# A change to a kernel

A Trainium2 kernel in raw Bass. Each change is traced through the code before it is run; then its result is given, and at the end why.

## The inputs

From the reference program:

~~~python
kernel_name = 'mk_seq_postln_d2_jaxref_r8_61a16f'
~~~

The reference program's inputs, by name, type and shape:

~~~text
L0_attn_hidden_states: float32 [4, 1024, 128]
L0_attn_Wq: float32 [128, 128]
L0_attn_Wk: float32 [128, 128]
L0_attn_Wv: float32 [128, 128]
L0_attn_conv_q: float32 [128, 4]
L0_attn_conv_k: float32 [128, 4]
L0_attn_conv_v: float32 [128, 4]
L0_attn_Wb: float32 [4, 128]
L0_attn_Wmix: float32 [4, 128]
L0_attn_norm_w: float32 [32]
L0_attn_Wo: float32 [128, 128]
L0_ffn_router_w: float32 [8, 128]
L0_ffn_w1: float32 [8, 256, 128]
L0_ffn_w2: float32 [8, 128, 256]
L1_attn_a_param: float32 [128]
L1_attn_w_in: float32 [8, 16, 16]
L1_attn_w_a: float32 [8, 16, 16]
L1_ffn_w1_w: float32 [512, 128]
L1_ffn_w1_s: float32 [512]
L1_ffn_w2_w: float32 [512, 128]
L1_ffn_w2_s: float32 [512]
L1_ffn_h1_w: float32 [512, 512]
L1_ffn_h1_s: float32 [512]
L1_ffn_h2_w: float32 [512, 512]
L1_ffn_h2_s: float32 [512]
L1_ffn_w3_w: float32 [128, 512]
L1_ffn_w3_s: float32 [128]
~~~

## The kernel

This version passes the check below. Parts that the changes do not touch are left out, as marked.

~~~python
from contextlib import ExitStack
import numpy as np
import concourse.bass as bass
import concourse.mybir as mybir
from concourse.alu_op_type import AluOpType as ALU
F32 = mybir.dt.float32
F32R = mybir.dt.float32r
U32 = mybir.dt.uint32
ACT = mybir.ActivationFunctionType
AX = mybir.AxisListType
B, L, D = 4, 1024, 128
NH, DK, C = 4, 32, 32
TOK = 128
NT = L // TOK
W = B * TOK
CN = TOK // C
CT = B * CN
NC = NT * CT
TAPS = 4
HALO = TAPS - 1
E, HID = 8, 256
HC = HID // 128
FF = 512
FC = FF // 128
LN_EPS, RMS_EPS, L2_EPS = 1e-5, 1e-5, 1e-6
WF = 2 * FF + 2 * FC * FF + FC * 128
WM = 2 * E * HID
WCH = WF // NT
SK, SQ, SV, SATT, SKT, SVT = range(6)
NPACK = 6
C_ID, C_MEAN, C_HEAD, C_CAUSAL, C_EYE, C_SEL = 0, 128, 256, 384, 416, 448
N_CONST = C_SEL + E
V_S1, V_S2, V_HS1, V_HS2, V_S3, V_NORM, V_AP = 0, 4, 8, 12, 16, 17, 18
V_EPS, V_L2E, N_VEC = 19, 20, 21
def build(nc, io):
    ctx = ExitStack()
    with ctx:
        top = [(nc.sbuf_base + 63) // 64 * 64]
        def cols(shape):
            n = 4
            for d in shape[1:]:
                n *= d
            return (n + 31) // 32 * 32
        def over(name, shape, dt, at):
            return nc.alloc_sbuf_tensor_at(name, shape, dt, offset=at)
        def sb(name, shape, dt=F32):
            at = top[0]
            top[0] += cols(shape)
            return over(name, shape, dt, at)
        def ps(name):
            return ctx.enter_context(nc.psum_tensor(name, [128, 512], F32))
        def sem(name):
            return ctx.enter_context(nc.semaphore(name))
# ... lines 54 to 75 left out
        a1, a2, a3, a4, a5, oT = (sb(n, [128, W]) for n in ("a1", "a2", "a3", "a4", "a5", "oT"))
        temps = top[0]
        m1, m2, m3, m4 = (sb(n, [128, W]) for n in ("m1", "m2", "m3", "m4"))
# ... lines 79 to 90 left out
        fah = sb("fah", [128, FC, W], F32R); fal = sb("fal", [128, FC, W], F32R)
        at_fb = top[0]
        fbh = sb("fbh", [128, FC, W], F32R); fbl = sb("fbl", [128, FC, W], F32R)
        at_wm = top[0]
        wmh = sb("wmh", [128, WM], F32R); wml = sb("wml", [128, WM], F32R)
        wfh = sb("wfh", [128, WF], F32R); wfl = sb("wfl", [128, WF], F32R)
# ... lines 97 to 110 left out
        bank = [ps(f"bank{i}") for i in range(8)]
        t1, t2, t3, t4, t5 = a1, a2, a3, a4, a5
        O_G, O_U, O_H1, O_H2, O_W3 = 0, FF, 2 * FF, 2 * FF + FC * FF, 2 * FF + 2 * FC * FF
        O_UP, O_DN = 0, E * HID
# ... lines 115 to 126 left out
        S = {n: sem(n) for n in names}
# ... lines 128 to 130 left out
        START = """beta_proj qkv_proj qkv_act sq_done ss_done rs_ln rs_act kq_done qn_done gram_done bt_ready beta_tmp
# ... lines 132 to 135 left out
        def after(name, n):
            return S[name], n + (1 if name in START else 0)
        block = ctx.enter_context(nc.Block())
        V, A, P, G = nc.vector, nc.scalar, nc.tensor, nc.gpsimd
        def rep(ap, axis, n):
            shape = list(ap.shape)
            shape[axis] = n
            return ap.broadcast_to(shape)
        def heads(n):
            return rep(cst[:, C_HEAD:C_HEAD + 128].rearrange("p (o h c) -> p o h c", o=1, h=NH), 1, n)
        def f32(ap):
            return ap.bitcast(F32)
        def by_seq(ap):
            return ap.rearrange("p (b n) -> p b n", b=B)
        LN_EXP = "natural_log_exp_and_others"
        def by_chunk(ap):
            return ap.rearrange("p (c i) -> p c i", c=CT)
        def schedule(eng, dense, tails):
            dense(None, 0, None)
            tails(None, None, 0, None)
            dense(0, 1, None)
            tails(None, 0, 1, None)
            dense(1, 2, None)
            tails(0, 1, 2, None)
            dense(2, 3, 0)
            with eng.Fori(2, NT - 2) as t:
                tails(t - 1, t, t + 1, t - 2)
                dense(t + 1, t + 2, t - 1)
            tails(NT - 3, NT - 2, NT - 1, NT - 4)
            dense(NT - 1, None, NT - 3)
            tails(NT - 2, NT - 1, None, NT - 3)
            dense(None, None, NT - 2)
            tails(NT - 1, None, None, NT - 2)
            dense(None, None, NT - 1)
            tails(None, None, None, NT - 1)
        @block.sync
        def _(sp):
            def load_x(t):
                sp.dma_start(xt[:, :, :], io["xh"][:, bass.ds(t * B, B), :]).then_inc(S["x_in"], 16)
            def load_tile(t):
                sp.wait_ge(*after("y1", t))
                load_x(t)
                sp.wait_ge(*after("o_ready", t))
                sp.dma_start(pk[:, :, 1:, :], io["pack"][:, bass.ds(t * CT, CT), :, :]).then_inc(S["pk_loaded"], 16)
                sp.dma_start(tb[:, :, :, :].rearrange("p b n c -> p (b n) c"),
                             io["tt"][:, bass.ds(t * CT, CT), :]).then_inc(S["tb_in"], 16)
            def store_out(t):
                sp.wait_ge(*after("x4", t + 1))
                sp.dma_start(io["out"][:, bass.ds(t * W, W)], f1[:, :]).then_inc(S["out_stored"], 16)
            sp.dma_start(cst[:, :], io["cst"]).then_inc(S["cst_in"], 16)
            sp.dma_start(wqkv[:, :, :], io["wqkv"]).then_inc(S["conv_in"], 16)
            sp.dma_start(conv[:, :, :, :], io["conv"]).then_inc(S["conv_in"], 16)
            sp.dma_start(vec[:, :], io["vec"]).then_inc(S["w_in"], 16)
            sp.dma_start(wsm[:, :, :], io["wsm"]).then_inc(S["w_in"], 16)
            sp.dma_start(wr[:, :], io["wr"]).then_inc(S["fw_in"], 16)
            sp.dma_start(iota[:, :], io["iota"]).then_inc(S["fw_in"], 16)
            load_x(0)
            with sp.Fori(0, NT) as t:
                sp.wait_ge(*after("ws_lo", t))
                sp.dma_start(ws[:, :], io["wf"][:, bass.ds(t * WCH, WCH)]).then_inc(S["ws_in"], 16)
                sp.wait_ge(*after("beta_proj", t + 1))
                sp.wait_ge(S["xt_ready"], t + 1)
                sp.dma_start(xt[:, :, :], io["xh"][:, bass.ds((t + 1) * B, B), :]).then_inc(S["x_in"], 16)
                sp.wait_ge(*after("gram_read", 2 * t + 2))
                sp.dma_start(io["pack"][:, bass.ds(t * CT, CT), :, :], pk[:, :, 1:, :]).then_inc(S["pk_stored"], 16)
            sp.wait_ge(*after("qkv_proj", 3 * NT))
            sp.dma_start(stg[:, :], io["wm"]).then_inc(S["wm_in"], 16)
            sp.wait_ge(S["tt_read"], 8)
            sp.dma_start(io["tt"], kkc[:, :, :]).then_inc(S["tt_stored"], 16)
            sp.wait_ge(S["tt_stored"], 16)
            sp.wait_ge(*after("pk_stored", 16 * NT))
            def dense(m, a, f):
                pass
            def tails(f, m, a, l):
                if a is not None and (not isinstance(a, int) or a < NT - 1):
                    load_tile(a + 1)
                if l is not None:
                    store_out(l)
            load_tile(0)
            schedule(sp, dense, tails)
            sp.wait_ge(*after("out_stored", 16 * NT))
        @block.tensor
        def _(pe):
            def mm(out, lhsT, rhs, start=True, stop=True, skip=False):
                return P.matmul(out, lhsT, rhs, start=start, stop=stop, skip_group_check=skip)
            def mm3(out, wh, wl, xh, xl, start=True, stop=True):
                mm(out, wh, xl, start=start, stop=False)
                mm(out, wl, xh, start=False, stop=False)
                return mm(out, wh, xh, start=False, stop=stop)
            def flat(ap):
                return ap.rearrange("p h c -> p (h c)")
            def project(t):
                pe.wait_ge(S["x_in"], 16 * t + 16)
                pe.wait_ge(*after("bt_ready", t))
                mm(by_seq(bank[3][:, :]), wsm[:, 0, :], xv).then_inc(S["beta_proj"], 1)
                pe.wait_ge(S["xt_ready"], t + 1)
                for m in range(3):
                    pe.wait_ge(*after("qkv_act", 3 * t + m))
                    for k in range(TAPS):
                        i = mm3(by_seq(bank[m][:, :]), wtaph[:, m, k, :], wtapl[:, m, k, :],
                                xth[:, :, k:k + TOK], xtl[:, :, k:k + TOK], start=k == 0, stop=k == TAPS - 1)
                    i.then_inc(S["qkv_proj"], 1)
            def squares(t):
                for m in range(2):
                    pe.wait_ge(*after("sq_done", 2 * t + m + 1))
                    pe.wait_ge(*after("rs_ln", 2 * t))
                    mm(bank[4 + m][:, :], head_w, [t1, t2][m][:, :]).then_inc(S["ss_done"], 1)
            def gram(t):
                for g in range(2):
                    pe.wait_ge(*after("qn_done", t + 1))
                    pe.wait_ge(*after("kexp_done", 2 * t + g + 1))
                    pe.wait_ge(*after("gram_read", 2 * t))
                    for c in range(8):
                        i = mm(bank[6 + g][:, c * 64:(c + 1) * 64], flat(spread[:, c, :, :]),
                               flat(pk[:, g * 8 + c, SK:SQ + 1, :]))
                    i.then_inc(S["gram_done"], 1)
# ... lines 252 to 280 left out
            pe.wait_ge(*after("ws_lo", NT))
            def mean_product(n, t, src, bk):
                pe.wait_ge(*after("y" + n, t + 1))
                mm(bank[bk][:, :], mean_w, src[:, :]).then_inc(S["mu" + n], 1)
            def var_product(n, t, src, bk):
                pe.wait_ge(S["sq" + n], t + 1)
                mm(bank[bk][:, :], mean_w, src[:, :]).then_inc(S["var" + n], 1)
            def delta_wu(t, n):
                pe.wait_ge(S["texp_ready"], CN * t + n + 1)
                pe.wait_ge(S["pk_loaded"], 16 * t + 16)
                pe.wait_ge(*after("wu_ready", CN * t + n))
                for b in range(B):
                    i = mm(bank[0][:, b * 64:(b + 1) * 64], flat(texp[:, n % 2, b, :, :]),
                           flat(pk[:, b * CN + n, SKT:SVT + 1, :]))
                i.then_inc(S["m2_done"], 1)
            def delta_attn(t, n):
                k = CN * t + n
                pe.wait_ge(*after("wu_ready", k + 1))
                pe.wait_ge(*after("qp_step", 2 * k))
                for b in range(B):
                    i = mm(bank[1][:, b * 64:(b + 1) * 64], flat(spread[:, 2 * b, :, :]),
                           flat(pk[:, b * CN + n, SATT:SKT + 1, :]))
                i.then_inc(S["m4_done"], 1)
                pe.wait_ge(*after("o_copied", k))
                for b in range(B):
                    mm(bank[2][:, b * 64:(b + 1) * 64], flat(spread[:, 2 * b + 1, :, :]),
                       flat(pk[:, b * CN + n, SATT:SKT + 1, :]), start=b == 0, stop=False, skip=True)
            def delta_state(t, n):
                k = CN * t + n
                pe.wait_ge(*after("qp_step", 2 * k + 2))
                pe.wait_ge(*after("s_ready", k))
                for b in range(B):
                    i = mm(bank[2][:, b * 64:(b + 1) * 64], flat(sexp[:, b, :, :]),
                           flat(qpc[:, b, :, :]), start=False, stop=b == B - 1, skip=True)
                i.then_inc(S["os_done"], 1)
            def up(t, e):
                pe.wait_ge(*after("x1", t + 1))
                for c in range(HC):
                    pe.wait_ge(*after("gelu_done", 3 * (E * t + e) - 1 + c if e else 3 * E * t))
                    o = O_UP + e * HID + c * 128
                    mm3(bank[4 + c][:, :], wmh[:, o:o + 128], wml[:, o:o + 128], x1h[:, :], x1l[:, :])\
                        .then_inc(S["up_done"], 1)
            def gate_rows(t, e):
                pe.wait_ge(*after("gt_ready", t + 1))
                pe.wait_ge(*after("gb_ready", E * t + e))
                mm(bank[7][:, :], sel[0:40, e:e + 1].broadcast_to([40, 128]), gtT[0:40, :]).then_inc(S["gbp_done"], 1)
            def down(t, e):
                pe.wait_ge(*after("lo0", E * t + e + 1))
                pe.wait_ge(*after("yg_ready", E * t + e))
                for c in range(HC):
                    if c == 1:
                        pe.wait_ge(*after("lo1", E * t + e + 1))
                    o, s = O_DN + (e * HC + c) * 128, (e % 2) * HC + c
                    i = mm3(bank[6][:, :], wmh[:, o:o + 128], wml[:, o:o + 128], fbh[:, s, :], fbl[:, s, :],
                            start=c == 0, stop=c == HC - 1)
                i.then_inc(S["dn_done"], 1)
            def dense(m, a, f):
# ... lines 338 to 341 left out
                for e in range(E):
# ... lines 343 to 353 left out
                    if a is not None and e == 4:
# ... lines 355 to 357 left out
                        mm(by_seq(bank[3][:, :]), wsm[:, 1, :], xv).then_inc(S["mixl_done"], 1)
                    if m is not None and e:
                        down(m, e - 1)
                    if a is not None and e % 2 and e < E - 1:
                        delta_wu(a, e // 2 + 1)
                    if f is not None and e == E - 1:
                        if a is not None:
                            pe.wait_ge(*after("mix_act", a + 1))
                        var_product("4", f, f2, 3)
                if m is not None:
                    down(m, E - 1)
            def output_product(f):
                for c in range(FC):
                    pe.wait_ge(S["f2_ready"], FC * f + c + 1)
                    w = O_W3 + c * 128
                    i = mm3(bank[6][:, :], wfh[:, w:w + 128], wfl[:, w:w + 128], fah[:, c, :], fal[:, c, :],
                            start=c == 0, stop=c == FC - 1)
                i.then_inc(S["w3_done"], 1)
            def glu(f, c):
                o = 4 + 2 * (c % 2)
                pe.wait_ge(*after("g_act", FC * f + max(c - 1, 0)))
                g, u = O_G + c * 128, O_U + c * 128
                mm3(bank[o][:, :], wfh[:, g:g + 128], wfl[:, g:g + 128], x3h[:, :], x3l[:, :]).then_inc(S["g_done"], 1)
                pe.wait_ge(*after("glu_f", FC * f + max(c - 1, 0)))
                mm3(bank[o + 1][:, :], wfh[:, u:u + 128], wfl[:, u:u + 128], x3h[:, :], x3l[:, :]).then_inc(S["u_done"], 1)
            def hidden(f, o, base, xh, xl, ready, done):
                for c in range(FC):
                    if o == 0:
                        pe.wait_ge(*(after(ready, FC * f + c + 1)))
                    w = base + c * FF + o * 128
                    i = mm3(bank[4 + o][:, :], wfh[:, w:w + 128], wfl[:, w:w + 128], xh[:, c, :], xl[:, c, :],
                            start=c == 0, stop=c == FC - 1)
                i.then_inc(S[done], 1)
            def tails(f, m, a, l):
                if f is not None:
                    last = f + 2 if m is not None else NT
                    pe.wait_ge(*after("x3_ready", f + 1))
                    pe.wait_ge(*after("gelu_done", 3 * E * last))
                    glu(f, 0)
                if m is not None:
                    mean_product("2", m, m1, 0)
                if f is not None:
                    pe.wait_ge(*after("y4", f))
# ... lines 401 to 403 left out
                if a is not None:
                    pe.wait_ge(S["osq_done"], a + 1)
                    pe.wait_ge(*after("o_copied", CN * a + CN))
                    mm(bank[2][:, :], head_w, a2[:, :]).then_inc(S["oss_done"], 1)
                if f is not None:
                    glu(f, 2)
                if m is not None:
                    var_product("2", m, m2, 1)
                if f is not None:
                    glu(f, 3)
                    pe.wait_ge(*after("g_act", FC * f + FC - 1))
                    hidden(f, 0, O_H1, fah, fal, "fa_ready", "h1_done")
                    pe.wait_ge(*after("g_act", FC * f + FC))
                if a is not None:
                    pe.wait_ge(S["og_done"], a + 1)
                    if l is not None:
                        pe.wait_ge(*after("rs4", 2 * l + 1))
                    mm(bank[3][:, :], wsm[:, 2, :], a3[:, :]).then_inc(S["wo_done"], 1)
                if m is not None:
                    pe.wait_ge(S["x2"], m + 1)
                    mm(bank[0][:, :], wsm[:, 3, :], x2[:, :]).then_inc(S["lru_proj"], 1)
                    mm(bank[1][:, :], wsm[:, 4, :], x2[:, :]).then_inc(S["lru_proj"], 1)
                if f is not None:
                    hidden(f, 1, O_H1, fah, fal, "fa_ready", "h1_done")
                if a is not None:
                    pe.wait_ge(S["ors_done"], 2 * a + 2)
                    mean_product("1", a, a1, 2)
                if f is not None:
                    hidden(f, 2, O_H1, fah, fal, "fa_ready", "h1_done")
                if a is not None:
                    var_product("1", a, a2, 3)
                if f is not None:
                    hidden(f, 3, O_H1, fah, fal, "fa_ready", "h1_done")
                if m is not None:
                    pe.wait_ge(S["lru_t"], 2 * m + 2)
                    mean_product("3", m, m1, 0)
                if f is not None:
                    hidden(f, 0, O_H2, fbh, fbl, "fb_ready", "h2_done")
                if a is not None:
                    pe.wait_ge(*after("x1", a + 1))
                    for b in range(B):
                        i = mm(bank[2][:, b * E:(b + 1) * E], x1[:, b * TOK:(b + 1) * TOK], wr[:, :])
                    i.then_inc(S["r_done"], 1)
                if m is not None:
                    var_product("3", m, m2, 1)
                if f is not None:
                    hidden(f, 1, O_H2, fbh, fbl, "fb_ready", "h2_done")
                    hidden(f, 2, O_H2, fbh, fbl, "fb_ready", "h2_done")
                if a is not None:
                    pe.wait_ge(S["gate_ready"], a + 1)
                    for b in range(B):
                        i = mm(bank[3][0:E, b * TOK:(b + 1) * TOK], gate[:, b, :], ident)
                    i.then_inc(S["gtp_done"], 1)
                if f is not None:
                    hidden(f, 3, O_H2, fbh, fbl, "fb_ready", "h2_done")
                    pe.wait_ge(S["h2_act"], FC * f + FC)
                if m is not None:
                    pe.wait_ge(*after("d3", m + 1))
                    pe.wait_ge(*after("rs3", 2 * m + 1))
            schedule(pe, dense, tails)
        @block.scalar
        def _(act):
            eps = vec[:, V_EPS:V_EPS + 1]
            l2e = vec[:, V_L2E:V_L2E + 1]
# ... lines 468 to 472 left out
            with act.Fori(0, NT) as t:
# ... lines 474 to 485 left out
                act.wait_ge(S["ws_in"], 16 * t + 16)
                A.activation(wfh[:, bass.ds(t * WCH, WCH)], ws[:, :], ACT.Copy).then_inc(S["ws_hi"], 1)
                for m in range(2):
                    act.wait_ge(*after("ss_done", 2 * t + m + 1))
# ... lines 490 to 500 left out
            for g in range(2):
                c = slice(g * WM // 2, (g + 1) * WM // 2)
                A.activation(wmh[:, c], stg[:, c], ACT.Copy).then_inc(S["wm_hi"], 1)
            def square(n, t, src, dst):
                act.wait_ge(*after("d" + n, t + 1) if n in "134" else (S["d" + n], t + 1))
                A.activation(dst[:, :], src[:, :], ACT.Square).then_inc(S["sq" + n], 1)
            def rstd_ln(n, t, bk, dst):
                act.wait_ge(S["var" + n], t + 1)
                A.activation(dst[:, :], bank[bk][:, :], ACT.Ln, bias=eps).then_inc(S["rs" + n], 1)
            def rstd_exp(n, t, dst):
                act.wait_ge(*after("rs" + n, 2 * t + 1) if n in "34" else (S["rs" + n], 2 * t + 1))
                A.activation(dst[:, :], dst[:, :], ACT.Exp, scale=-0.5).then_inc(S["rs" + n], 1)
            def dense(m, a, f):
                for e in range(E):
                    if m is not None:
# ... lines 516 to 522 left out
                        act.wait_ge(*after("dn_done", E * m + max(e - 1, 0)))
                        A.activation(fbh[:, s, :], bank[4][:, :], ACT.Gelu).then_inc(S["gelu_done"], 1)
                        act.wait_ge(S["up_done"], HC * k + 2)
                        act.wait_ge(*after("lo1", k))
# ... lines 527 to 538 left out
            def silu(f, c):
                act.wait_ge(S["g_done"], FC * f + c + 1)
                act.wait_ge(*after("glu_f", FC * f + max(c - 1, 0)))
                A.activation(gb[:, c % 2, :], bank[4 + 2 * (c % 2)][:, :], ACT.Silu,
                             scale=vec[:, V_S1 + c:V_S1 + c + 1]).then_inc(S["g_act"], 1)
            def gelu(f, o, done, acted, v, free, n):
                act.wait_ge(S[done], FC * f + o + 1 + (1 if done in START else 0))
                act.wait_ge(*after(free, n))
                A.activation(hf[:, o % 2, :], bank[4 + o][:, :], ACT.Gelu, scale=vec[:, v + o:v + o + 1])\
                    .then_inc(S[acted], 1)
            def gelu1(f, o):
                if o < 2:
                    gelu(f, o, "h1_done", "h1_act", V_HS1, "fa_ready", FC * f + 3 + o)
                else:
                    gelu(f, o, "h1_done", "h1_act", V_HS1, "fb_ready", FC * f + o - 1)
            def gelu2(f, o):
                if o < 2:
                    gelu(f, o, "h2_done", "h2_act", V_HS2, "fb_ready", FC * f + 3 + o)
                else:
                    gelu(f, o, "h2_done", "h2_act", V_HS2, "f2_ready", FC * f + o - 1)
            def tails(f, m, a, l):
                F_, M_, A_, L_ = f is not None, m is not None, a is not None, l is not None
                if F_:
                    act.wait_ge(*after("yg_ready", E * (f + 2 if M_ else NT)))
                    silu(f, 0)
                if A_:
                    act.wait_ge(*after("o_ready", a + 1))
                    A.activation(a2[:, :], a1[:, :], ACT.Square).then_inc(S["osq_done"], 1)
                if F_:
                    silu(f, 1)
                if M_:
                    square("2", m, m1, m2)
                if F_:
                    silu(f, 2)
                    silu(f, 3)
                if A_:
                    act.wait_ge(S["oss_done"], a + 1)
                    A.activation(a5[:, :], bank[2][:, :], ACT.Ln, scale=1.0 / DK, bias=eps).then_inc(S["ors_done"], 1)
                if L_:
                    rstd_ln("4", l, 3, f3)
                if M_:
                    rstd_ln("2", m, 1, m3)
                if A_:
                    act.wait_ge(S["ors_done"], 2 * a + 1)
                    A.activation(a5[:, :], a5[:, :], ACT.Exp, scale=-0.5).then_inc(S["ors_done"], 1)
                if M_:
                    rstd_exp("2", m, m3)
                if L_:
                    rstd_exp("4", l, f3)
                if F_:
                    gelu1(f, 0)
                if M_:
                    act.wait_ge(S["x2"], m + 1)
                    act.wait_ge(S["lru_proj"], 2 * m + 1)
                    A.activation(m1[:, :], bank[0][:, :], ACT.Tanh, scale=0.5).then_inc(S["lru_t"], 1)
                    act.wait_ge(S["lru_proj"], 2 * m + 2)
                    A.activation(m2[:, :], bank[1][:, :], ACT.Tanh, scale=0.5).then_inc(S["lru_t"], 1)
                if F_:
                    gelu1(f, 1)
                if A_ or M_:
                    A.preload_act_table_set(LN_EXP)
                if M_:
                    act.wait_ge(S["lru_t"], 2 * m + 2)
                    A.activation(m4[:, :], m2[:, :], ACT.Exp, scale=spv[:, 11:12], bias=spv[:, 11:12])\
                        .then_inc(S["lru_a"], 1)
                    A.activation(m3[:, :], m2[:, :], ACT.Exp, scale=spv[:, 10:11], bias=spv[:, 10:11])\
                        .then_inc(S["lru_a"], 1)
                    act.wait_ge(S["lru_m"], m + 1)
                    A.activation(m4[:, :], m4[:, :], ACT.Ln, scale=-1.0).then_inc(S["lru_l"], 1)
                    act.wait_ge(S["lru_l"], m + 1)
                    A.activation(m4[:, :], m4[:, :], ACT.Exp, scale=0.5).then_inc(S["lru_mult"], 1)
                if A_:
                    square("1", a, a1, a2)
                    rstd_ln("1", a, 3, a4)
                    rstd_exp("1", a, a4)
                if F_:
                    gelu1(f, 2)
                    gelu1(f, 3)
                if M_:
                    square("3", m, m1, m2)
                if F_:
                    gelu2(f, 0)
                if M_:
                    A.preload_act_table_set(LN_EXP)
                    rstd_ln("3", m, 1, m3)
                    rstd_exp("3", m, m3)
                if F_:
                    gelu2(f, 1)
                if A_:
                    act.wait_ge(S["tk3"], a + 1)
                    A.activation(gw[:, :, 0], gw[:, :, 1], ACT.Tanh, scale=0.5).then_inc(S["th_done"], 1)
                if F_:
                    gelu2(f, 2)
                    gelu2(f, 3)
            schedule(act, dense, tails)
        @block.gpsimd
        def _(pool):
            for name in START:
                pool.sem_inc(S[name], 1)
            pool.wait_ge(S["cst_in"], 16)
            pool.wait_ge(S["conv_in"], 32)
            G.tensor_tensor(wtap[:, :, :, :], rep(wqkv[:, :, :].rearrange("p m (o n) -> p m o n", o=1), 2, TAPS),
                            conv[:, :, :, :], ALU.mult).then_inc(S["wtap_f"], 1)
            pool.wait_ge(S["wtap_hi"], 1)
            G.tensor_tensor(wtapl[:, :, :, :], wtap[:, :, :, :], f32(wtaph[:, :, :, :]), ALU.subtract)\
                .then_inc(S["wtap_done"], 1)
            with pool.Fori(0, NT) as t:
# ... lines 646 to 651 left out
                cs = bass.ds(t * WCH, WCH)
                G.tensor_tensor(wfl[:, cs], ws[:, :], f32(wfh[:, cs]), ALU.subtract).then_inc(S["ws_lo"], 1)
            pool.wait_ge(S["kkt_read"], 8)
            pool.wait_ge(S["tinit"], 2)
# ... lines 656 to 670 left out
            def t_spread(a, n):
                pool.wait_ge(S["tb_in"], 16 * a + 16)
                pool.wait_ge(*after("m2_done", CN * a + max(n - 1, 0)))
                G.tensor_tensor(texp[:, n % 2, :, :, :], rep(tb[:, :, n:n + 1, :], 2, NH), heads(B), ALU.mult)\
                    .then_inc(S["texp_ready"], 1)
            def dense(m, a, f):
                for e in range(E):
                    if m is not None:
                        k = E * m + e
                        pool.wait_ge(S["hi1"], k + 1)
                        s = (e % 2) * HC + 1
                        G.tensor_tensor(fbl[:, s, :], hf[:, 1, :], f32(fbh[:, s, :]), ALU.subtract)\
# ... lines 683 to 693 left out
            def tails(f, m, a, l):
                if f is not None:
                    for c in range(FC):
                        pool.wait_ge(S["glu_hi"], FC * f + c + 1)
                        G.tensor_tensor(fal[:, c, :], hf[:, c % 2, :], f32(fah[:, c, :]), ALU.subtract)\
                            .then_inc(S["fa_ready"], 1)
                    for o in range(FC):
                        pool.wait_ge(S["h1_hi"], FC * f + o + 1)
                        G.tensor_tensor(fbl[:, o, :], hf[:, o % 2, :], f32(fbh[:, o, :]), ALU.subtract)\
                            .then_inc(S["fb_ready"], 1)
                    for o in range(FC):
                        pool.wait_ge(S["h2_hi"], FC * f + o + 1)
                        G.tensor_tensor(fal[:, o, :], hf[:, o % 2, :], f32(fah[:, o, :]), ALU.subtract)\
                            .then_inc(S["f2_ready"], 1)
                if a is not None and (not isinstance(a, int) or a < NT - 1):
                    t_spread(a + 1, 0)
                    t_spread(a + 1, 1)
# ... lines 711 to 714 left out
        def _(dve):
# ... lines 716 to 724 left out
            def sp_op(i):
                i.then_inc(S["sp_step"], 1)
                n_sp[0] += 1
                dve.wait_ge(S["sp_step"], n_sp[0])
# ... lines 729 to 745 left out
            def split_x(t):
                dve.wait_ge(S["x_in"], 16 * t + 16)
                dve.wait_ge(*after("qkv_proj", 3 * t))
                V.tensor_copy(xth[:, :, :], xt[:, :, :]).then_inc(S["xt_hi"], 1)
                dve.wait_ge(S["xt_hi"], t + 1)
                tt(xtl[:, :, :], xt[:, :, :], f32(xth[:, :, :]), ALU.subtract).then_inc(S["xt_ready"], 1)
# ... lines 752 to 809 left out
            dve.wait_ge(S["tt_stored"], 16)
            def centre(n, t, buf, bk):
                dve.wait_ge(S["mu" + n], t + 1)
                tt(buf[:, :], buf[:, :], bank[bk][:, :], ALU.subtract).then_inc(S["d" + n], 1)
            def scale(n, t, buf, rs, out):
                dve.wait_ge(*after("rs" + n, 2 * t + 2) if n in "34" else (S["rs" + n], 2 * t + 2))
                return tt(out[:, :], buf[:, :], rs[:, :], ALU.mult)
            def delta_spread(t, n):
                k = CN * t + n
                dve.wait_ge(*after("m2_done", k + 1))
                dve.wait_ge(*after("os_done", k))
                tt(spread[:, :, :, :], rep(bank[0][:, 0:256].rearrange("p (s o c) -> p s o c", s=8, o=1), 2, NH),
                   heads(8), ALU.mult).then_inc(S["wu_ready"], 1)
            def delta_qp(t, n):
                k = CN * t + n
                dve.wait_ge(S["m4_done"], k + 1)
                bk = bank[1][:, 0:256].rearrange("p (b s c) -> p b s c", b=B, s=2)
                tt(qpc[:, :, 0, :], pk[:, n:CT:CN, SQ, :], bk[:, :, 0, :], ALU.subtract).then_inc(S["qp_step"], 1)
                tt(qpc[:, :, 1, :], rep(eye.rearrange("p (o c) -> p o c", o=1), 1, B), bk[:, :, 1, :],
                   ALU.subtract).then_inc(S["qp_step"], 1)
            def delta_out(t, n):
                k = CN * t + n
                dve.wait_ge(*after("os_done", k + 1))
                ob = bank[2][:, 0:256].rearrange("p (b s c) -> p b s c", b=B, s=2)
                for h in range(NH):
                    i = V.transpose(sexp[32 * h:32 * h + 32, :, h, :], ob[32 * h:32 * h + 32, :, 1, :])
                i.then_inc(S["s_ready"], 1)
                V.tensor_copy(oT[:, :].rearrange("p (b n c) -> p b n c", b=B, n=CN)[:, :, n, :], ob[:, :, 0, :])\
                    .then_inc(S["o_copied"], 1)
            def gated(m, e):
                k = E * m + e
                dve.wait_ge(*after("dn_done", k + 1))
                dve.wait_ge(*after("gb_ready", k + 1))
                dve.wait_ge(*after("acc_ready", (E - 1) * m + max(e - 1, 0)))
                tt(yg[:, e % 2, :], bank[6][:, :], gb[:, e % 2, :], ALU.mult).then_inc(S["yg_ready"], 1)
            def dense(m, a, f):
                if a is not None:
                    delta_spread(a, 0)
                for e in range(E):
                    if m is not None:
# ... lines 850 to 852 left out
                        dve.wait_ge(*after("dn_done", E * m + max(e - 1, 0)))
                        tt(fbl[:, s, :], hf[:, 0, :], f32(fbh[:, s, :]), ALU.subtract).then_inc(S["lo0"], 1)
                        dve.wait_ge(*after("gelu_done", 3 * k + 3))
                        V.tensor_copy(fbh[:, s + 1, :], hf[:, 1, :]).then_inc(S["hi1"], 1)
                    if a is not None:
                        (delta_out if e % 2 else delta_qp)(a, e // 2)
# ... lines 859 to 863 left out
                    if e == 0:
                        x = m - 1 if m is not None else f + 1 if f is not None else NT
                        if not isinstance(x, int) or 0 <= x < NT:
                            if f is not None:
                                dve.wait_ge(*after("y4", f + 1))
                            scale("3", x, m1, m3, x3).then_inc(S["x3_hi"], 1)
                            dve.wait_ge(S["x3_hi"], 2 * x + 1)
                            V.tensor_copy(x3h[:, :], x3[:, :]).then_inc(S["x3_hi"], 1)
# ... lines 872 to 879 left out
                if a is not None:
# ... lines 881 to 886 left out
                    dve.wait_ge(S["mix_o"], 2 * a + 2)
                    stt(by_chunk(a1[:, :]), by_chunk(a3[:, :]), 0.5, vT, ALU.mult, ALU.add).then_inc(S["o_ready"], 1)
                if m is not None:
                    gated(m, E - 1)
                    dve.wait_ge(*after("acc_ready", (E - 1) * (m + 1)))
                    dve.wait_ge(*after("yg_ready", E * (m + 1)))
                    tt(m1[:, :], acc[:, :], yg[:, (E - 1) % 2, :], ALU.add).then_inc(S["y2"], 1)
            def tails(f, m, a, l):
                F_, M_, A_, L_ = f is not None, m is not None, a is not None, l is not None
                def glu(c):
                    k = FC * f + c
                    dve.wait_ge(*after("g_act", k + 1))
                    dve.wait_ge(S["u_done"], k + 1)
                    if c == 0:
                        dve.wait_ge(*after("lo1", E * (f + 2 if M_ else NT)))
                    dve.wait_ge(*after("fa_ready", FC * f + max(c - 1, 0)))
                    stt(hf[:, c % 2, :], bank[5 + 2 * (c % 2)][:, :], vec[:, V_S2 + c:V_S2 + c + 1],
                        gb[:, c % 2, :], ALU.mult, ALU.mult).then_inc(S["glu_f"], 1)
                    dve.wait_ge(*after("glu_f", k + 1))
                    V.tensor_copy(fah[:, c, :], hf[:, c % 2, :]).then_inc(S["glu_hi"], 1)
                def hi(o, acted, done, dst, used, n):
                    dve.wait_ge(S[acted], FC * f + o + 1)
                    dve.wait_ge(*after(used, n))
                    V.tensor_copy(dst[:, o, :], hf[:, o % 2, :]).then_inc(S[done], 1)
                def hi1(o):
                    if F_:
                        hi(o, "h1_act", "h1_hi", fbh, "h2_done", FC * f)
                def hi2(o):
                    if F_:
                        hi(o, "h2_act", "h2_hi", fah, "h1_done", FC * f + FC)
                if F_:
                    glu(0)
                if M_:
                    centre("2", m, m1, 0)
                if F_:
                    glu(1)
                    glu(2)
                    glu(3)
                if A_:
                    dve.wait_ge(S["ors_done"], 2 * a + 2)
                    stt(a3[:, :], a1[:, :], vec[:, V_NORM:V_NORM + 1], a5[:, :], ALU.mult, ALU.mult)\
                        .then_inc(S["og_done"], 1)
                if M_:
                    scale("2", m, m1, m3, x2).then_inc(S["x2"], 1)
                if L_:
                    scale("4", l, f1, f3, f1).then_inc(S["x4"], 1)
                hi1(0)
                if A_:
                    dve.wait_ge(S["wo_done"], a + 1)
                    tt(by_seq(a1[:, :]), by_seq(bank[3][:, :]), xv, ALU.add).then_inc(S["y1"], 1)
                if M_:
                    dve.wait_ge(S["lru_t"], 2 * m + 1)
                    stt(m1[:, :], m1[:, :], 1.0, x2[:, :], ALU.add, ALU.mult).then_inc(S["lru_gx"], 1)
                    dve.wait_ge(S["lru_a"], 2 * m + 1)
                    ts(m4[:, :], m4[:, :], 1.0, -1e-19, ALU.subtract, ALU.min).then_inc(S["lru_m"], 1)
                    dve.wait_ge(S["lru_mult"], m + 1)
                    dve.wait_ge(S["lru_gx"], m + 1)
                    stt(m1[:, :], m1[:, :], 0.5, m4[:, :], ALU.mult, ALU.mult).then_inc(S["lru_b"], 1)
                    dve.wait_ge(S["lru_b"], m + 1)
                    dve.wait_ge(*after("hst_ready", m))
                    for b in range(B):
                        c = slice(b * TOK, (b + 1) * TOK)
                        i = V.tensor_tensor_scan(m2[:, c], m3[:, c], m1[:, c], hst[:, b:b + 1], ALU.mult, ALU.add)
                    i.then_inc(S["lru_scan"], 1)
                    dve.wait_ge(S["lru_scan"], m + 1)
                    V.tensor_copy(hst[:, :], m2[:, TOK - 1:W:TOK]).then_inc(S["hst_ready"], 1)
                    tt(m1[:, :], m2[:, :], x2[:, :], ALU.add).then_inc(S["y3"], 1)
                hi1(1)
                if A_:
                    centre("1", a, a1, 2)
                hi1(2)
                if A_:
                    dve.wait_ge(*after("gelu_done", 3 * E * a))
                    scale("1", a, a1, a4, x1).then_inc(S["x1_hi"], 1)
                    dve.wait_ge(S["x1_hi"], 2 * a + 1)
                    V.tensor_copy(x1h[:, :], x1[:, :]).then_inc(S["x1_hi"], 1)
                    dve.wait_ge(S["x1_hi"], 2 * a + 2)
                    tt(x1l[:, :], x1[:, :], f32(x1h[:, :]), ALU.subtract).then_inc(S["x1"], 1)
                hi1(3)
                if M_:
                    centre("3", m, m1, 0)
                hi2(0)
                if A_:
                    dve.wait_ge(S["r_done"], a + 1)
                    V.tensor_copy(lg[:, :, :], bank[2][:, 0:B * E].rearrange("p (b e) -> p b e", b=B))\
                        .then_inc(S["lg_ready"], 1)
                    dve.wait_ge(*after("lg_ready", a + 1))
                    V.memset(mf[:, :, :], 0.0)
                    for b in range(B):
                        i = V.max(mx[:, b, :], lg[:, b, :])
                    i.then_inc(S["tk1"], 1)
# ... lines 978 to 980 left out
                        i = V.max_index(mi[:, b, :], mx[:, b, :], lg[:, b, :])
                    i.then_inc(S["tk2"], 1)
                    dve.wait_ge(S["tk2"], a + 1)
                    V.tensor_copy(mf[:, :, :], mi[:, :, 0:2]).then_inc(S["tk4"], 1)
                    dve.wait_ge(S["tk4"], a + 1)
                    for s in range(2):
                        i = tt(gt2[:, :, s, :], rep(iota[:, :].rearrange("p (o e) -> p o e", o=1), 1, B),
                               rep(mf[:, :, s:s + 1], 2, E), ALU.is_equal)
                    i.then_inc(S["tk5"], 1)
                hi2(1)
                if A_:
                    dve.wait_ge(S["th_done"], a + 1)
                    ts(gw[:, :, 1], gw[:, :, 0], -0.5, 0.5, ALU.mult, ALU.add).then_inc(S["tk6"], 1)
                    dve.wait_ge(S["tk6"], 2 * a + 1)
                    ts(gw[:, :, 0], gw[:, :, 0], 0.5, 0.5, ALU.mult, ALU.add).then_inc(S["tk6"], 1)
                    dve.wait_ge(S["tk6"], 2 * a + 2)
                    dve.wait_ge(S["tk5"], a + 1)
                    for s in range(2):
                        i = tt(gt2[:, :, s, :], gt2[:, :, s, :], rep(gw[:, :, s:s + 1], 2, E), ALU.mult)
                    i.then_inc(S["tk7"], 1)
                    dve.wait_ge(S["tk7"], a + 1)
                    tt(gate[:, :, :], gt2[:, :, 0, :], gt2[:, :, 1, :], ALU.add).then_inc(S["gate_ready"], 1)
                hi2(2)
                hi2(3)
                if A_:
                    dve.wait_ge(S["gtp_done"], a + 1)
                    V.tensor_copy(gtT[0:E, :], bank[3][0:E, :]).then_inc(S["gt_hi"], 1)
# ... lines 1008 to 1010 left out
def _layout(a):
    f = lambda n: np.asarray(a[n], dtype=np.float32)
    T = lambda m: np.ascontiguousarray(m.T)
    x = f("L0_attn_hidden_states")
    xp = np.pad(x, ((0, 0), (HALO, 0), (0, 0)))
    xh = np.stack([xp[b, t * TOK:t * TOK + TOK + HALO].T for t in list(range(NT)) + [NT - 1] for b in range(B)], axis=1)
    order = ("k", "q", "v")
    wqkv = np.stack([f(f"L0_attn_W{m}").T for m in order], axis=1)
    conv = np.stack([np.broadcast_to(f(f"L0_attn_conv_{m}").T[None], (128, TAPS, 128)) for m in order], axis=1)
    rep = lambda m: np.repeat(m, DK, axis=0).T
    def blocks(w):
        out = np.zeros((128, 128), np.float32)
        s = w.shape[1]
        for h in range(w.shape[0]):
            out[h * s:(h + 1) * s, h * s:(h + 1) * s] = w[h]
        return out
# ... lines 1027 to 1044 left out
    vec[:, V_NORM] = np.tile(f("L0_attn_norm_w"), NH)
# ... lines 1046 to 1056 left out
def program(nc, ins):
    io = {n: nc.dram_tensor(f"in_{n}", v.shape, F32, kind="ExternalInput").ap() for n, v in ins.items()}
    io["out"] = nc.dram_tensor("out_0", (128, NT * W), F32, kind="ExternalOutput").ap()
    io["pack"] = nc.dram_tensor("pack", (128, NC, NPACK - 1, C), F32, kind="Internal").ap()
    io["tt"] = nc.dram_tensor("tt", (128, NC, C), F32, kind="Internal").ap()
    build(nc, io)
def kernel(**inputs):
    import concourse.bacc as bacc
    from concourse.bass_utils import run_bass_kernel_spmd
    ins = _layout(inputs)
    nc = bacc.Bacc("TRN2", target_bir_lowering=False, num_devices=1)
    program(nc, ins)
    r = run_bass_kernel_spmd(nc, [{f"in_{n}": v for n, v in ins.items()}], core_ids=[0])
    out = r.results[0]["out_0"]
    return out.reshape(128, NT, B, TOK).transpose(2, 1, 3, 0).reshape(B, L, D)
~~~

## The check

Each version is built for the chip and then run in the instruction-level simulator with its race detector on. The run must end, and the outputs must be finite and agree with the reference within bounds. A version can fail by a data race, a semaphore race, a deadlock, NaN or inf, wrong values, a read of memory that it has not written, or a refusal by the build. The simulator fills memory that was never written with NaN and refuses most reads of bytes that still belong to an earlier tile. The race detector takes semaphore waits and drains, with what follows from them, as order. Queue order serves between TensorE's matmuls and transposes, except in the row-tile case below; on another engine it does not order a compute instruction's write after an earlier compute instruction's read, whatever the distance. It also counts as data races, when nothing orders them, two engines on one PSUM bank and 32-partition quadrant, reads included; two matmuls from different row tiles of one tiling mode into one bank and quadrant; and two Pool instructions in which different Q7 cores both read or both write the same 16 partitions, the cores being counted from each operand's start partition. A wait on an engine's compute instruction covers its earlier compute instructions. Most reads of SBUF or PSUM bytes last written under another tensor's name are refused, padding included.

## Change 1, to the kernel above

~~~diff
--- before.py
+++ after.py
@@ -381,13 +381,16 @@
                 pe.wait_ge(*after("glu_f", FC * f + max(c - 1, 0)))
                 mm3(bank[o + 1][:, :], wfh[:, u:u + 128], wfl[:, u:u + 128], x3h[:, :], x3l[:, :]).then_inc(S["u_done"], 1)
             def hidden(f, o, base, xh, xl, ready, done):
-                for c in range(FC):
-                    if o == 0:
-                        pe.wait_ge(*(after(ready, FC * f + c + 1)))
-                    w = base + c * FF + o * 128
-                    i = mm3(bank[4 + o][:, :], wfh[:, w:w + 128], wfl[:, w:w + 128], xh[:, c, :], xl[:, c, :],
+                for c, p in [(c, p) for c in range(FC - 1) for p in (o, o + 1)] + [(FC - 1, o), (FC - 1, o + 1)]:
+                    if o == 0 and p == 0:
+                        pe.wait_ge(*after(ready, FC * f + c + 1))
+                    if base == O_H2 and c == 0:
+                        pe.wait_ge(S["h1_act"], FC * f + p + 1)
+                    w = base + c * FF + p * 128
+                    i = mm3(bank[4 + p][:, :], wfh[:, w:w + 128], wfl[:, w:w + 128], xh[:, c, :], xl[:, c, :],
                             start=c == 0, stop=c == FC - 1)
-                i.then_inc(S[done], 1)
+                    if c == FC - 1:
+                        i.then_inc(S[done], 1)
             def tails(f, m, a, l):
                 if f is not None:
                     last = f + 2 if m is not None else NT
@@ -412,8 +415,9 @@
                 if f is not None:
                     glu(f, 3)
                     pe.wait_ge(*after("g_act", FC * f + FC - 1))
+                    pe.wait_ge(*after("glu_f", FC * f + FC - 1))
                     hidden(f, 0, O_H1, fah, fal, "fa_ready", "h1_done")
-                    pe.wait_ge(*after("g_act", FC * f + FC))
+                    pe.wait_ge(*after("glu_f", FC * f + FC))
                 if a is not None:
                     pe.wait_ge(S["og_done"], a + 1)
                     if l is not None:
@@ -423,8 +427,6 @@
                     pe.wait_ge(S["x2"], m + 1)
                     mm(bank[0][:, :], wsm[:, 3, :], x2[:, :]).then_inc(S["lru_proj"], 1)
                     mm(bank[1][:, :], wsm[:, 4, :], x2[:, :]).then_inc(S["lru_proj"], 1)
-                if f is not None:
-                    hidden(f, 1, O_H1, fah, fal, "fa_ready", "h1_done")
                 if a is not None:
                     pe.wait_ge(S["ors_done"], 2 * a + 2)
                     mean_product("1", a, a1, 2)
@@ -433,11 +435,6 @@
                 if a is not None:
                     var_product("1", a, a2, 3)
                 if f is not None:
-                    hidden(f, 3, O_H1, fah, fal, "fa_ready", "h1_done")
-                if m is not None:
-                    pe.wait_ge(S["lru_t"], 2 * m + 2)
-                    mean_product("3", m, m1, 0)
-                if f is not None:
                     hidden(f, 0, O_H2, fbh, fbl, "fb_ready", "h2_done")
                 if a is not None:
                     pe.wait_ge(*after("x1", a + 1))
@@ -445,17 +442,18 @@
                         i = mm(bank[2][:, b * E:(b + 1) * E], x1[:, b * TOK:(b + 1) * TOK], wr[:, :])
                     i.then_inc(S["r_done"], 1)
                 if m is not None:
-                    var_product("3", m, m2, 1)
+                    pe.wait_ge(S["lru_t"], 2 * m + 2)
+                    mean_product("3", m, m1, 0)
                 if f is not None:
-                    hidden(f, 1, O_H2, fbh, fbl, "fb_ready", "h2_done")
                     hidden(f, 2, O_H2, fbh, fbl, "fb_ready", "h2_done")
                 if a is not None:
                     pe.wait_ge(S["gate_ready"], a + 1)
                     for b in range(B):
                         i = mm(bank[3][0:E, b * TOK:(b + 1) * TOK], gate[:, b, :], ident)
                     i.then_inc(S["gtp_done"], 1)
+                if m is not None:
+                    var_product("3", m, m2, 1)
                 if f is not None:
-                    hidden(f, 3, O_H2, fbh, fbl, "fb_ready", "h2_done")
                     pe.wait_ge(S["h2_act"], FC * f + FC)
                 if m is not None:
                     pe.wait_ge(*after("d3", m + 1))
@@ -587,14 +585,15 @@
                     rstd_exp("4", l, f3)
                 if F_:
                     gelu1(f, 0)
+                    gelu1(f, 1)
                 if M_:
                     act.wait_ge(S["x2"], m + 1)
                     act.wait_ge(S["lru_proj"], 2 * m + 1)
                     A.activation(m1[:, :], bank[0][:, :], ACT.Tanh, scale=0.5).then_inc(S["lru_t"], 1)
                     act.wait_ge(S["lru_proj"], 2 * m + 2)
                     A.activation(m2[:, :], bank[1][:, :], ACT.Tanh, scale=0.5).then_inc(S["lru_t"], 1)
-                if F_:
-                    gelu1(f, 1)
+                if A_:
+                    square("1", a, a1, a2)
                 if A_ or M_:
                     A.preload_act_table_set(LN_EXP)
                 if M_:
@@ -608,7 +607,6 @@
                     act.wait_ge(S["lru_l"], m + 1)
                     A.activation(m4[:, :], m4[:, :], ACT.Exp, scale=0.5).then_inc(S["lru_mult"], 1)
                 if A_:
-                    square("1", a, a1, a2)
                     rstd_ln("1", a, 3, a4)
                     rstd_exp("1", a, a4)
                 if F_:
@@ -618,11 +616,6 @@
                     square("3", m, m1, m2)
                 if F_:
                     gelu2(f, 0)
-                if M_:
-                    A.preload_act_table_set(LN_EXP)
-                    rstd_ln("3", m, 1, m3)
-                    rstd_exp("3", m, m3)
-                if F_:
                     gelu2(f, 1)
                 if A_:
                     act.wait_ge(S["tk3"], a + 1)
@@ -630,6 +623,10 @@
                 if F_:
                     gelu2(f, 2)
                     gelu2(f, 3)
+                if M_:
+                    A.preload_act_table_set(LN_EXP)
+                    rstd_ln("3", m, 1, m3)
+                    rstd_exp("3", m, m3)
             schedule(act, dense, tails)
         @block.gpsimd
         def _(pool):
@@ -931,9 +928,11 @@
                 if L_:
                     scale("4", l, f1, f3, f1).then_inc(S["x4"], 1)
                 hi1(0)
+                hi1(1)
                 if A_:
                     dve.wait_ge(S["wo_done"], a + 1)
                     tt(by_seq(a1[:, :]), by_seq(bank[3][:, :]), xv, ALU.add).then_inc(S["y1"], 1)
+                    centre("1", a, a1, 2)
                 if M_:
                     dve.wait_ge(S["lru_t"], 2 * m + 1)
                     stt(m1[:, :], m1[:, :], 1.0, x2[:, :], ALU.add, ALU.mult).then_inc(S["lru_gx"], 1)
@@ -951,10 +950,6 @@
                     dve.wait_ge(S["lru_scan"], m + 1)
                     V.tensor_copy(hst[:, :], m2[:, TOK - 1:W:TOK]).then_inc(S["hst_ready"], 1)
                     tt(m1[:, :], m2[:, :], x2[:, :], ALU.add).then_inc(S["y3"], 1)
-                hi1(1)
-                if A_:
-                    centre("1", a, a1, 2)
-                hi1(2)
                 if A_:
                     dve.wait_ge(*after("gelu_done", 3 * E * a))
                     scale("1", a, a1, a4, x1).then_inc(S["x1_hi"], 1)
@@ -962,10 +957,10 @@
                     V.tensor_copy(x1h[:, :], x1[:, :]).then_inc(S["x1_hi"], 1)
                     dve.wait_ge(S["x1_hi"], 2 * a + 2)
                     tt(x1l[:, :], x1[:, :], f32(x1h[:, :]), ALU.subtract).then_inc(S["x1"], 1)
+                hi1(2)
                 hi1(3)
                 if M_:
                     centre("3", m, m1, 0)
-                hi2(0)
                 if A_:
                     dve.wait_ge(S["r_done"], a + 1)
                     V.tensor_copy(lg[:, :, :], bank[2][:, 0:B * E].rearrange("p (b e) -> p b e", b=B))\
@@ -987,6 +982,7 @@
                         i = tt(gt2[:, :, s, :], rep(iota[:, :].rearrange("p (o e) -> p o e", o=1), 1, B),
                                rep(mf[:, :, s:s + 1], 2, E), ALU.is_equal)
                     i.then_inc(S["tk5"], 1)
+                hi2(0)
                 hi2(1)
                 if A_:
                     dve.wait_ge(S["th_done"], a + 1)
~~~

### Trace

1. Hunks in order.
 - PE `hidden`: computes bank pair 4+o and 5+o, adds an `h1_act` wait before H2's c=0, and increments `done` once per bank.
 - PE `tails`: a `glu_f` +3 wait before H1; the `g_act` +4 wait becomes `glu_f` +4. `hidden` is now called with o=0 and o=2 only. mean3 (bank 0) moves after the router, var3 (bank 1) after the gate transpose.
 - ACT: `gelu1(1)` before the tanhs; `square("1")` before the LRU exps; rstd3 after `gelu2(3)`.
 - DVE: `hi1(1)` and `centre("1")` earlier, `hi1(2)` after x1, `hi2(0)` after tk5.

2. The generated list for o=0: (0,0),(0,1),(1,0),(1,1),(2,0),(2,1),(3,0),(3,1). Each p has start at c=0 and stop at c=3, in its own bank, so `first_mm` in one bank leaves the other bank's bits alone. Increments come at (3,0) then (3,1), so `h1_done` advances 1,2, then 3,4 for o=2. `gelu` waits for `FC*f+o+1` with the START offset, which still names the right bank. Weight column `base + c*FF + p*128` at p=3, c=3 on H2 is 3072+1536+384=4992, ending at 5120, where O_W3 begins. Shapes hold.

3. Operand readiness. For o=0 the wait `after(ready, FC*f+c+1)` runs at p==0, and p=1 follows in the PE queue. For o=2 no wait is made, but the preceding o=0 call has passed `ready` +4. Between those calls nothing rewrites fah/fal: `hi2` waits `h1_done` +4. Nor fbh/fbl: where their next writer is dense, ACT reaches dense only after `gelu2(3)` has waited for H2's fourth `h2_done`; otherwise it is the next trip's `hi1`, which waits for `h2_done`. DVE's fbl writes in dense follow ACT's gelu.

4. Bank reuse at H1. Bank 4 holds g of c=2, read by `silu(f,2)`; `g_act` +3 covers it. Bank 5 holds u of c=2, read by DVE `glu(2)`. Could the early p=1 matmul collide with that read? The added `after("glu_f", FC*f+FC-1)` is the third increment, exactly glu(2). Banks 6 and 7 hold g and u of c=3: the `glu_f` +4 wait covers DVE's read of bank 7, and DVE's `after("g_act", k+1)` had covered silu's read of bank 6. Dropping the `g_act` wait loses nothing.

5. Bank reuse at H2. Banks 4 to 7 are read by gelu1(0..3). The new wait `S["h1_act"], FC*f+p+1` runs at c=0 for each p: 1,2 in the first call, 3,4 in the second. `hi` uses `S[acted]` raw with the same counts, so no START offset is missing. For f=0 values are 1..4, for f=1 5..8, for f=7 29..32. H1's c=0 does not take this wait.

6. hf slots. gelu1(0) waits `fa_ready` +3, gelu1(1) +4; Pool's fal reads of slots 0 and 1 are finished. gelu1(2) waits `fb_ready` +1 and gelu1(3) +2, whose producers need hi1(0) and hi1(1); both now precede y1 on DVE. gelu2(0),(1) need `fb_ready` +3,+4; gelu2(2),(3) need `f2_ready` +1,+2, which come from hi2(0),(1). Every slot is released through Pool after DVE's copy.

7. Full cycle test, middle trip with f, m, a, l all present. H1 pair 0 needs `fa_ready` +4, supplied by glu(3) on DVE and Pool; glu(3) needs only matmuls already issued. PE's og_done comes from DVE before hi1(0). gelu1(0),(1) need H1 pair 0, so hi1(0),(1) finish. wo then lets y1 proceed. PE waits x2, issued on DVE before hi1(0), then performs lru_proj, then mean1 after y1. centre1 follows, and ACT's early square1 gets d1 without needing any LRU result. This part is acyclic.

8. LRU next. ACT has issued both tanhs before square1, then the exps; DVE alternates through lru_a, lru_m, lru_mult with the same handshake. PE meanwhile runs H1 pair 2 without waits on DVE, then var1 after sq1. ACT Ln/Exp for rstd1 follows lru_mult. DVE reaches x1 after y3. All producers are ahead of the consumers.

9. H2 pair 0 needs `fb_ready` +3,+4. Those need hi1(2),(3), now after x1 on DVE. Could x1 need something after H2 on PE? It needs rs1, from var1, which is ahead of H2. gelu1(2),(3) stand after rstd1 on ACT and need H1 pair 2, also ahead. That loop is open.

10. centre3 needs mu3, now after H2 pair 0 and the router. The router needs x1, already issued on DVE before centre3. square3 blocks gelu2(0) until d3, but mean3 needs no gelu2. DVE then gets r_done. Line gap: the tk3 producer is in lines 978-980, before tk4/tk5 and thus before the moved hi2(0), so it does not depend on that move. hi2(0),(1) receive h2_act from gelu2(0),(1), both before ACT's tk3 wait. th_done then gives gate_ready. H2 pair 2 is issued before PE waits gate_ready; gtp and var3 follow. gelu2(2),(3) have their `f2_ready`, and rstd3 gets var3. PE's last waits on `h2_act` +4, d3 and rs3 are met, and DVE receives gtp_done before dense.

11. Data moved with the relocated operations. mean1 writes bank 2 after the `ors_done` wait; centre1 reads it after mu1. y1's write of a1 reaches centre1 through y1, PE, mu1. og's earlier read of a1 is ordered through og_done and wo_done. square1 writes a2 after ACT waited oss_done, so head_w's read is over. var1 enters bank 3 after sq1, hence after DVE's y1 read. The router enters bank 2 after x1, hence after centre1.

12. mean3 enters bank 0 after lru_t +2, and reads m1 after y3. square3 overwrites m2 after d3, which covers the scan, hst copy and y3 on DVE; ACT's exp reads of m2 are covered through lru_mult. var3 enters bank 1 after the tanh read. rstd3 overwrites m3 after d3, past the scan. The delayed bank 1 read is still closed before the next dense by PE's `after("rs3", 2*m+1)`; bank 0 by d3. gtp enters bank 3 after rstd1 via x1.

13. Edges. With a only (first tails), square1, rstd1, router and gate run with no hidden calls and no missing supplier. With f only (last), `h1_act` and `glu_f` have the same counts, and H1/H2 chain through hi1, Pool and gelu as in step 9. With m and a but no f, mean3 follows x1 and nothing waits on h semaphores.

14. Activation tables: square1 now follows Tanh or gelu, before the `LN_EXP` preload. The Trainium skill's "ScalarE: Activation LUTs" page says a back-end pass puts a load before each activation needing one; Square was also used next to Silu in this kernel. rstd3 keeps its own preload.

15. No fault is found. The riskiest new access is the p=1 matmul into bank 5 just after glu(2), closed by `pe.wait_ge(*after("glu_f", FC * f + FC - 1))`; the next is H2 into banks 4 to 7, closed by the `h1_act` wait. A pass is forecast, with residual doubt for the unseen dense lines.

Verdict before the run: it passes the check (chance of passing: 88 in 100).

### Result

The version passed the check.

## Why change 1 passed

A near version failed with a data race:

~~~text
PsumBankConflict: PSUM bank conflict (core 0): PE WRITE(bank5) and the earlier Activation READ(bank5) both use PSUM bank 5, partitions 0-31, and nothing orders them: the earlier instruction is Activation instruction #603 and engine PE is only synchronized with Activation instructions through #602.
Prior Instruction I-3983 : ACT Activation wait:S[fa_ready]>=29 out=[dt.float32@hf_76_set+512:[[1024, 128], [1, 512]]] in=[dt.float32@bank5_set:[[512, 128], [1, 512]], 0, dt.float32@vec_50_set+9:[[21, 128], [1, 1]], 0] func=ActivationFunctionType.Gelu  update:S[h1_act]++1
[cut]
~~~

From that version to this one:

~~~diff
--- before.py
+++ after.py
@@ -385,4 +385,6 @@
                     if o == 0 and p == 0:
                         pe.wait_ge(*after(ready, FC * f + c + 1))
+                    if base == O_H2 and c == 0:
+                        pe.wait_ge(S["h1_act"], FC * f + p + 1)
                     w = base + c * FF + p * 128
                     i = mm3(bank[4 + p][:, :], wfh[:, w:w + 128], wfl[:, w:w + 128], xh[:, c, :], xl[:, c, :],
~~~

The easiest place to break was the paired H2 call. `hidden(f, 0, O_H2, ...)` now writes bank 5 at c=0, p=1, while `gelu1(f, 1)` is what reads bank 5. The operand wait, `after(ready, FC * f + c + 1)`, asks at c=0 for just the first `fb_ready` of the trip, which reaches back to `gelu1(f, 0)`. The added `pe.wait_ge(S["h1_act"], FC * f + p + 1)` asks for 4f+2 at p=1, the increment of `gelu1(f, 1)` itself.

The near version lacks those two lines. Its message names a Gelu that reads bank 5 with scale `vec_50_set+9`, i.e. `V_HS1 + 1`. Its wait value 29 is 4f+4 plus the START offset, so f=6. PE is synchronized through #602, likely `gelu1(6, 0)`, and not through #603.

That trip is `tails(NT - 2, NT - 1, None, NT - 3)`, with a=None. Where a is present, `var_product("1", ...)` waits for sq1, and square1 follows `gelu1(f, 1)` on ACT, so bank 5 is covered there anyway. In the second H2 call, banks 6 and 7 already follow `fb_ready` +4.

The message states the rule: the PE write and ACT read share a bank and partitions unordered. The Trainium skill's "PSUM — Partial Sum Buffer" page calls that a collision error on the chip.

The trace in hindsight. The forecast was right. Step 5 decided it: it matches the `h1_act` counts 1,2 then 3,4 to gelu1's bank reads, the lines whose removal gives the near version's race. No step on order or counts is false. Step 14 misstates one detail: in the first trip, with a only, square1 follows the Exp on `a5`, not Tanh or gelu; the verdict does not rest on it. Step 13 lists trips with a only, f only, and m with a, but omits f and m without a (f=6), the trip in the message; the step 5 wait holds there too. Step 15 ranks the `glu_f` wait first, and removing that wait was not run. Step 10 rested on left-out lines for tk3, and the residual doubt was the unseen dense lines; the pass settles both for the simulator.

To carry over. When a matmul loop is changed to fill two PSUM banks at once, check that the wait before each bank's first write reaches that bank's last reader, and repeat the check in the edge trips where another stage's waits drop out.
